# A change to a kernel

A Trainium2 kernel in Tile. Each change is traced through the code before it is run; then its result is given, and at the end why.

## The inputs

From the reference program:

~~~python
kernel_name = 'mk_conv_preact_d2_conv_nchw256_f8a961'
def setup_inputs(seed: int = 0):
    np.random.seed(seed)
    _w = jnp.asarray
    def _rec_inputs():
        import jax
        import jax.numpy as jnp
        _gk = jax.random.key(seed)
        x = -0.0002928 + 1 * jax.random.normal(jax.random.fold_in(_gk, 1), (4, 256, 64, 64), jnp.float32)
        return x
    x = _rec_inputs()
    def _L0_conv_setup():
        import jax, jax.numpy as jnp
        import numpy as np
        from jax import lax
        NUM_HEADS = 8
        HEAD_DIM = 32
        DIM = NUM_HEADS * HEAD_DIM
        SR = 2
        B, H, W = (4, 64, 64)
        key = jax.random.key(seed)
        ks = jax.random.split(key, 6)
        x = jax.random.normal(ks[0], (B, DIM, H, W), dtype=jnp.float32)
        Wq = jax.random.normal(ks[1], (DIM, DIM), dtype=jnp.float32) * (1.0 / np.sqrt(DIM))
        Wk = jax.random.normal(ks[2], (DIM, DIM, SR, SR), dtype=jnp.float32) * (1.0 / np.sqrt(DIM * SR * SR))
        Wv = jax.random.normal(ks[3], (DIM, DIM, SR, SR), dtype=jnp.float32) * (1.0 / np.sqrt(DIM * SR * SR))
        rel_h = jax.random.normal(ks[4], (1, NUM_HEADS, HEAD_DIM, 1, H // SR), dtype=jnp.float32)
        rel_w = jax.random.normal(ks[5], (1, NUM_HEADS, HEAD_DIM, W // SR, 1), dtype=jnp.float32)
        return {'x': x, 'Wq': Wq, 'Wk': Wk, 'Wv': Wv, 'rel_h': rel_h, 'rel_w': rel_w}
    _L0_conv_all = _L0_conv_setup()
    _L0_conv_in = {k: v for k, v in _L0_conv_all.items() if k in ('Wq', 'Wk', 'Wv', 'rel_h', 'rel_w', )}
    del _L0_conv_all
    def _L1_conv_setup():
        import jax, jax.numpy as jnp
        import numpy as np
        from jax import lax
        DIM = 256
        NUM_HEADS = 8
        AREA = 4
        HEAD_DIM = DIM // NUM_HEADS
        def _conv1x1(x, w, b):
            return jnp.einsum('bchw,oc->bohw', x, w) + b[None, :, None, None]
        def _dwconv7(x, w, b):
            y = lax.conv_general_dilated(x, w, window_strides=(1, 1), padding=[(3, 3), (3, 3)], dimension_numbers=('NCHW', 'OIHW', 'NCHW'), feature_group_count=x.shape[1])
            return y + b[None, :, None, None]
        key = jax.random.key(seed)
        ks = jax.random.split(key, 7)
        B, C, H, W = (4, DIM, 64, 64)
        x = jax.random.normal(ks[0], (B, C, H, W), dtype=jnp.float32)
        s = 0.02
        w_qkv = jax.random.normal(ks[1], (3 * C, C), dtype=jnp.float32) * s
        b_qkv = jnp.zeros((3 * C,), dtype=jnp.float32)
        w_pe = jax.random.normal(ks[2], (C, 1, 7, 7), dtype=jnp.float32) * s
        b_pe = jnp.zeros((C,), dtype=jnp.float32)
        w_proj = jax.random.normal(ks[3], (C, C), dtype=jnp.float32) * s
        b_proj = jnp.zeros((C,), dtype=jnp.float32)
        return {'x': x, 'w_qkv': w_qkv, 'b_qkv': b_qkv, 'w_pe': w_pe, 'b_pe': b_pe, 'w_proj': w_proj, 'b_proj': b_proj}
    _L1_conv_all = _L1_conv_setup()
    _L1_conv_in = {k: v for k, v in _L1_conv_all.items() if k in ('w_qkv', 'b_qkv', 'w_pe', 'b_pe', 'w_proj', 'b_proj', )}
    del _L1_conv_all
    return {
        "x": x,
        "L0_conv_Wq": _L0_conv_in["Wq"],
        "L0_conv_Wk": _L0_conv_in["Wk"],
        "L0_conv_Wv": _L0_conv_in["Wv"],
        "L0_conv_rel_h": _L0_conv_in["rel_h"],
        "L0_conv_rel_w": _L0_conv_in["rel_w"],
        "L1_conv_w_qkv": _L1_conv_in["w_qkv"],
        "L1_conv_b_qkv": _L1_conv_in["b_qkv"],
        "L1_conv_w_pe": _L1_conv_in["w_pe"],
        "L1_conv_b_pe": _L1_conv_in["b_pe"],
        "L1_conv_w_proj": _L1_conv_in["w_proj"],
        "L1_conv_b_proj": _L1_conv_in["b_proj"],
    }
~~~

## The kernel

This version passes the check below. Parts that the changes do not touch are left out, as marked.

~~~python
from collections import deque
from contextlib import ExitStack
import concourse.bass as bass
import concourse.tile as tile
from concourse import mybir
from concourse.masks import make_identity
from concourse._compat import with_exitstack
FP = mybir.dt.float32
I32 = mybir.dt.int32
AF = mybir.ActivationFunctionType
ALU = mybir.AluOpType
AX = mybir.AxisListType
P = 128
B, C, HH, WW = 4, 256, 64, 64
N = HH * WW
CT = C // P
NH, HD = 8, 32
NAREA = 4
TA = N // NAREA
RA = HH // NAREA
MK = 1024
NKT = MK // P
CH = 512
NCH = N // CH
RC = CH // WW
HALO = 3
RH = HH // 2
PW = WW + 2 * HALO
RP = RA + 2 * HALO
XP = WW + 8
BAND = HH // 2 + 2 * HALO
BROWS = 42
TC = 8
NTAP = 49
EPS = 1e-5
SCALE = HD ** -0.5
MAX_STEPS = [[0, 1], [2, 3], [4], [5], [6], [7], [], []]
LIMIT = 1e25
BLOCKS = [("A", b) for b in range(B)] + [("B", b) for b in range(B)]
UNITS = 2 * NCH
# ... lines 41 to 58 left out
):
    nc = tc.nc
    V, S, G, T = nc.vector, nc.scalar, nc.gpsimd, nc.tensor
    const = ctx.enter_context(tc.tile_pool(name="const", bufs=1))
    pool = ctx.enter_context(tc.tile_pool(name="work", bufs=1))
    psum = ctx.enter_context(tc.tile_pool(name="psum", bufs=1, space=bass.MemoryType.PSUM))
    dram = ctx.enter_context(tc.tile_pool(name="dram", bufs=1, space=bass.MemoryType.DRAM))
    xv = x.rearrange("b (t p) n -> b p t n", p=P)
    ov = out.rearrange("b (t p) n -> b p t n", p=P)
    xmid = [[dram.tile([P, CT, CH], FP, name=f"xmid_{b}_{c}") for c in range(NCH)] for b in range(B)]
    attd = [[dram.tile([P, CT, CH], FP, name=f"attd_{b}_{c}") for c in range(NCH)] for b in range(B - 1)]
    vals = dram.tile([HH + 2 * HALO + BROWS - BAND, C, B, XP], FP, name="vals")
    conv = dram.tile([C, B, N], FP, name="conv")
    bands = dram.tile([C // TC, 9, BROWS + HH // 2 - 1, TC], FP, name="bands")
    def chunk_tile(name):
        return pool.tile([P, CT, CH], FP, tag="chunk", name=name, bufs=6)
    def load_chunk(b, c, name):
        xc = chunk_tile(f"{name}_{b}_{c}")
        nc.sync.dma_start(xc, xv[b][:, :, c * CH : (c + 1) * CH])
        return xc
    first = [pool.tile([P, CT, CH], FP, tag="p", name=f"first_{c}", bufs=10) for c in range(NCH)]
    for c in range(NCH):
        nc.sync.dma_start(first[c], xv[0][:, :, c * CH : (c + 1) * CH])
    wq0_sb = const.tile([P, CT, C], FP, name="wq0_sb")
    wk0_sb = const.tile([P, CT, 4, C], FP, name="wk0_sb")
    wv0_sb = const.tile([P, CT, 4, C], FP, name="wv0_sb")
    wqkv_sb = const.tile([P, CT, 3, C], FP, name="wqkv_sb")
    wp_sb = const.tile([P, CT, C], FP, name="wp_sb")
# ... lines 87 to 89 left out
    relh_sb = const.tile([P, CT, 32], FP, name="relh_sb")
    relw_sb = const.tile([P, CT, 32], FP, name="relw_sb")
# ... lines 92 to 95 left out
    bqkv_sb = const.tile([P, 3, CT], FP, name="bqkv_sb")
    nc.sync.dma_start(bqkv_sb, bqkv.rearrange("k (t p) -> p k t", p=P))
    bpe_sb = const.tile([P, CT], FP, name="bpe_sb")
    nc.sync.dma_start(bpe_sb, bpe.rearrange("(t p) -> p t", p=P))
    bproj_sb = const.tile([P, CT], FP, name="bproj_sb")
    nc.sync.dma_start(bproj_sb, bproj.rearrange("(t p) -> p t", p=P))
    bpv_sb = const.tile([P, CT], FP, name="bpv_sb")
    V.tensor_add(bpv_sb, bpe_sb, bqkv_sb[:, 2, :])
    gmat = const.tile([P, P // 8, 8], FP, name="gmat")
# ... lines 105 to 114 left out
    neghalf = const.tile([P, CT], FP, name="neghalf")
    G.memset(neghalf, -0.5)
    ones = const.tile([P, HD], FP, name="ones")
    G.memset(ones, 1.0)
    eps = const.tile([P, 1], FP, name="eps")
    G.memset(eps, EPS)
    vouts = [const.tile([P, CT, RC, XP], FP, name=f"vout_{n}") for n in range(2)]
    for vout in vouts:
        G.memset(vout, 0.0)
    sums = const.tile([P, 2, len(BLOCKS) * UNITS], FP, name="sums")
    def product(out, lhsT, rhs, start, stop):
        for i in range(4):
            cols = slice(HD * i, HD * i + HD)
            T.matmul(out[cols, :], lhsT=lhsT[:, cols], rhs=rhs, start=start, stop=stop)
    def ps_pair(name):
        return psum.tile([P, 2, CH], FP, tag="s", name=name, bufs=3)
    def ps_side(name):
        return psum.tile([P, CH], FP, tag="side", name=name, bufs=1)
    plan = {}
    def at(g, j, f):
        g, j = g + int(j // NKT), int(j % NKT)
        plan.setdefault((g, j), []).append(f)
    side = deque()
    def task(parts, f, *args):
        side.append([parts, f(*args)])
    def advance():
        side[0][0] -= 1
        try:
            next(side[0][1])
        except StopIteration:
            assert side[0][0] == 0
            side.popleft()
    def need(made, key):
        while key not in made:
            advance()
        return made[key]
    stats, norms = {}, {}
    def stats_of(key):
        if key not in stats:
            stats[key] = pool.tile([P, CT, NCH, 6], FP, tag="st", name=f"st_{key[0]}{key[1]}", bufs=2)
        return stats[key]
    def plan_norm(key, g, j):
        name = f"{key[0]}{key[1]}"
        made = {}
        def aggregate():
            for tag, cols in (("mv", 2), ("gmean", 1), ("dev", 1), ("gvar", 1)):
                shape = [P, CT, cols] if cols > 1 else [P, CT]
                made[tag] = pool.tile(shape, FP, tag=tag, name=f"{tag}_{name}", bufs=2)
            mv = made["mv"]
            for t in range(CT):
                V.bn_aggr(out=mv[:, t, :], in_=stats[key][:, t].rearrange("p c s -> p (c s)"))
        def means():
            mv, mean, dev = made["mv"], made["gmean"], made["dev"]
            ps = ps_pair(f"gm_{name}")[:, 0, :CT]
            T.matmul(ps, lhsT=gmat, rhs=mv[:, :, 0], start=True, stop=True)
            S.copy(mean, ps)
            V.tensor_sub(dev, mv[:, :, 0], mean)
            V.tensor_mul(dev, dev, dev)
            V.tensor_add(dev, dev, mv[:, :, 1])
        def variances():
            ps = ps_pair(f"gv_{name}")[:, 0, :CT]
            T.matmul(ps, lhsT=gmat, rhs=made["dev"], start=True, stop=True)
            S.activation(made["gvar"], ps, AF.Identity, bias=eps)
            norm = pool.tile([P, 2, CT], FP, tag="norm", name=f"norm_{name}", bufs=8)
            shift, rstd = norm[:, 0, :], norm[:, 1, :]
            G.tensor_tensor(rstd, made["gvar"], neghalf, ALU.pow)
            G.tensor_tensor(shift, made["gmean"], rstd, ALU.mult)
            G.tensor_scalar(shift, shift, -1.0, None, ALU.mult)
            norms[key] = shift, rstd
        at(g, j, aggregate)
        at(g, j + 1, means)
        at(g, j + 3, variances)
    def normalize(key, dst, src, t):
        shift, rstd = norms[key]
        S.activation(dst, src, AF.Identity, bias=shift[:, t : t + 1], scale=rstd[:, t : t + 1])
    qs, ks, vs, atts, dens, avs = {}, {}, {}, {}, {}, {}
    def k_tile(key):
        return pool.tile([P, 2, MK], FP, tag="k", name="k_" + "_".join(map(str, key)), bufs=2)
    def v_tile(key):
        return pool.tile([P, NKT, C], FP, tag="v", name="v_" + "_".join(map(str, key)), bufs=2)
    def scores(unit, j):
        q, k = unit[1](), unit[2]()
        p = [pool.tile([P, 2, CH], FP, tag="p", name="p", bufs=10) for _ in range(2)]
        pairs = [ps_pair("s"), ps_pair("s")]
        for h in range(4):
            rows = slice(HD * h, HD * h + HD)
            T.matmul(
                pairs[h // 2][:, h % 2, :], lhsT=k[rows, unit[0], j * P : (j + 1) * P], rhs=q[rows, :],
                start=True, stop=True,
            )
        for i in range(2):
            S.activation(p[i], pairs[i], AF.Exp, scale=SCALE)
        return p
    def weighted(unit, j, p, av):
        v = unit[3]()
        for h in range(4):
            T.matmul(
                av[HD * h : HD * h + HD, :], lhsT=v[:, j, unit[0] * P + HD * h : unit[0] * P + HD * h + HD],
                rhs=p[h // 2][:, h % 2, :], start=(j == 0), stop=(j == NKT - 1),
            )
    def divisors(g, p):
        dens[g] = ps_pair("den")[:, 0, :]
        for h in range(4):
            T.matmul(
                dens[g][HD * h : HD * h + HD, :], lhsT=ones, rhs=p[h // 2][:, h % 2, :], start=True, stop=True,
            )
    def divide(g, unit):
        den_sb = pool.tile([P, CH], FP, tag="den", name="den_sb", bufs=1)
        few = pool.tile([P, 2, CH // HD], FP, tag="few", name="few", bufs=2)
        rows = dram.tile([4, CH], FP, tag="rows", name=f"rows_{g}", bufs=4)
        S.copy(den_sb, dens.pop(g))
        if g == len(units) - 1:
            rb = pool.tile([P, CH], FP, tag="p", name="rb", bufs=10)
            V.reciprocal(rb, den_sb)
            V.tensor_mul(unit[4]()[:, unit[0], :], avs.pop(g), rb)
            V.tensor_reduce(sums[:, 0, g : g + 1], den_sb, AX.X, ALU.add)
            V.tensor_reduce(sums[:, 1, g : g + 1], rb, AX.X, ALU.add)
            return
        nc.sync.dma_start(rows, den_sb[0:P:HD, :])
        nc.sync.dma_start(few[:, 0, :], rows.rearrange("h (q n) -> (h q) n", n=CH // HD))
        made = {}
        def reciprocals():
            rb = made["rb"] = pool.tile([P, CH], FP, tag="rb", name="rb", bufs=1)
            recs = dram.tile([4, CH], FP, tag="recs", name=f"recs_{g}", bufs=4)
            V.reciprocal(few[:, 1, :], few[:, 0, :])
            V.tensor_reduce(sums[:, :, g], few, AX.X, ALU.add)
            nc.sync.dma_start(recs.rearrange("h (q n) -> (h q) n", n=CH // HD), few[:, 1, :])
            for h in range(4):
                nc.sync.dma_start(rb[HD * h : HD * h + HD, :], recs[h : h + 1, :].to_broadcast([HD, CH]))
        def multiply():
            V.tensor_mul(unit[4]()[:, unit[0], :], avs.pop(g), made["rb"])
        at(g + 1, 5, reciprocals)
        at(g + 2, 1, multiply)
    def att_of(key):
        if key not in atts:
            atts[key] = pool.tile([P, CT, CH], FP, tag="att", name="att_" + "_".join(map(str, key)), bufs=1)
        return atts[key]
    def plan_a(b, u, prep):
        key = ("A", b)
        early = prep - (5 if b > 1 else 0)
        areas = {}
        seen = {}
        def look(c):
            seen[c] = first[c] if b == 0 else load_chunk(b, c, "xs")
        def add_stats(c):
            for t in range(CT):
                V.bn_stats(out=stats_of(key)[:, t, c, :], in_=seen[c][:, t, :])
        taps = {}
        def load(a):
            areas[a] = [first[2 * a + half] if b == 0 else load_chunk(b, 2 * a + half, "xa") for half in range(2)]
        def make_taps(a):
            h = pool.tile([P, CT, TA], FP, tag="h", name=f"taps_{b}_{a}", bufs=3)
            taps[a] = h.rearrange("p t (u w n) -> p t u w n", u=2, w=2)
            for half, part in enumerate(areas.pop(a)):
                pixels = part.rearrange("p t (i u j w) -> p t u w i j", u=2, w=2, j=32)
                for t in range(CT):
                    for i in range(2):
                        normalize(
                            key,
                            taps[a][:, t, i, :, P * half : P * half + P].rearrange("p w (i j) -> p w i j", j=32),
                            pixels[:, t, i], t,
                        )
        def make_k(a, qd):
            if "k" not in taps:
                taps["k"] = k_tile(key)
            k, ps = taps["k"], ps_side(f"k0ps_{b}_{a}_{qd}")[:, :256]
            for n in range(8):
                t, i, w = n // 4, n // 2 % 2, n % 2
                product(
                    ps, lhsT=wk0_sb[:, t, 2 * i + w, qd * P : (qd + 1) * P], rhs=taps[a][:, t, i, w],
                    start=(n == 0), stop=(n == 7),
                )
                if n % 2 and n < 7:
                    yield
            S.copy(k[:, qd, a * 256 : (a + 1) * 256], ps)
            if a == NAREA - 1:
                rows = k[:, qd, :].rearrange("p (i j) -> p i j", j=32)
                V.tensor_add(rows, rows, relh_sb[:, qd : qd + 1, :].to_broadcast([P, 32, 32]))
                V.tensor_add(rows, rows, relw_sb[:, qd, :].unsqueeze(2).to_broadcast([P, 32, 32]))
                if qd == 1:
                    ks[key] = k
        def make_v(a, m):
            if "v" not in taps:
                taps["v"] = v_tile(key)
            v, ps = taps["v"], ps_side(f"v0ps_{b}_{a}_{m}")[:, :C]
            for n in range(8):
                t, i, w = n // 4, n // 2 % 2, n % 2
                product(
                    ps, lhsT=taps[a][:, t, i, w, m * P : (m + 1) * P], rhs=wv0_sb[:, t, 2 * i + w, :],
                    start=(n == 0), stop=(n == 7),
                )
                if n % 2 and n < 7:
                    yield
            S.copy(v[:, 2 * a + m, :], ps)
            if a == NAREA - 1 and m == 1:
                vs[key] = v
        for c in range(NCH):
            at(early + c // 2, 4 * (c % 2), lambda c=c: look(c))
            at(early + c // 2, 4 * (c % 2) + 3, lambda c=c: add_stats(c))
        plan_norm(key, early + 4, 1)
        for a in range(NAREA):
            g = early + 5.5 + (prep + 14 - early - 5.5) / NAREA * a
            at(0, int(NKT * (g - 0.8)), lambda a=a: load(a))
            at(0, int(NKT * (g - 0.3)), lambda a=a: make_taps(a))
            for n in range(2):
                at(0, int(NKT * (g + 0.6 * n)), lambda a=a, n=n: task(4, make_k, a, n))
                at(0, int(NKT * (g + 0.6 * n + 1.2)), lambda a=a, n=n: task(4, make_v, a, n))
        xcs, hqs, made_q = {}, {}, {}
        def fetch(c):
            hqs[c] = load_chunk(b, c, "hq")
        def norm_chunk(c):
            for t in range(CT):
                normalize(key, hqs[c][:, t, :], hqs[c][:, t, :], t)
        def make_q(c, qd):
            if qd == 0:
                made_q[c] = pool.tile([P, 2, CH], FP, tag="q", name=f"q0_{b}_{c}", bufs=2)
            hq, ps = hqs[c], ps_side(f"q0ps_{b}_{c}_{qd}")
            for t in range(CT):
                product(
                    ps, lhsT=wq0_sb[:, t, qd * P : (qd + 1) * P], rhs=hq[:, t, :], start=(t == 0), stop=(t == CT - 1)
                )
                if t == 0:
                    yield
            S.copy(made_q[c][:, qd, :], ps)
            if qd == 1:
                qs["A", b, c] = made_q.pop(c)
                hqs.pop(c)
        def load_residual(c):
            xcs[c] = load_chunk(b, c, "xc")
        def add_residual(c):
            V.tensor_add(xcs[c], xcs[c], atts["A", b, c])
        def store_chunk(c):
            xc = xcs.pop(c)
            for t in range(CT):
                V.bn_stats(out=stats_of(("B", b))[:, t, c, :], in_=xc[:, t, :])
            nc.sync.dma_start(xmid[b][c], xc)
        for c in range(NCH):
            g = u + 2 * c
            at(g - 3, 4, lambda c=c: fetch(c))
# ... lines 354 to 365 left out
                lambda n=n: att_of(("A", b, n // 2)),
            )
            for n in range(UNITS)
        ]
    def plan_b(b, u):
        key = ("B", b)
        hs = {}
        def load(a):
            hs[a] = pool.tile([P, CT, TA], FP, tag="h", name=f"h1_{b}_{a}", bufs=3)
            for half in range(2):
                nc.sync.dma_start(hs[a][:, :, half * CH : (half + 1) * CH], xmid[b][2 * a + half])
        def norm(a):
            for t in range(CT):
                normalize(key, hs[a][:, t, :], hs[a][:, t, :], t)
        kvs = {}
        def make_k(a, qd, half):
            if qd == 0 and half == 0:
                kvs["k"] = k_tile(("B", b, a))
            k, ps = kvs["k"], ps_side(f"k1ps_{b}_{a}_{qd}_{half}")
            for t in range(CT):
                product(
                    ps, lhsT=wqkv_sb[:, t, 1, qd * P : (qd + 1) * P],
                    rhs=hs[a][:, t, half * CH : (half + 1) * CH], start=(t == 0), stop=(t == CT - 1),
                )
                if t == 0:
                    yield
            S.activation(
                k[:, qd, half * CH : (half + 1) * CH], ps, AF.Identity, bias=bqkv_sb[:, 1, qd : qd + 1]
            )
            if qd == 1 and half == 1:
                ks["B", b, a] = k
        def make_v(a, n):
            if n == 0:
                kvs["v"] = v_tile(("B", b, a))
            v, ps = kvs["v"], ps_side(f"v1ps_{b}_{a}_{n}").rearrange("p (m c) -> p m c", m=2)
            for m in range(2):
                kt = 2 * n + m
                for t in range(CT):
                    product(
                        ps[:, m, :], lhsT=hs[a][:, t, kt * P : (kt + 1) * P],
                        rhs=wqkv_sb[:, t, 2, :], start=(t == 0), stop=(t == CT - 1),
                    )
                if m == 0:
                    yield
            S.copy(v[:, 2 * n : 2 * n + 2, :], ps)
            if n == 3:
                vs["B", b, a] = v
        def make_q(c, qd):
            if qd == 0:
                kvs["q"] = pool.tile([P, 2, CH], FP, tag="q", name=f"q1_{b}_{c}", bufs=2)
            q, ps = kvs["q"], ps_side(f"q1ps_{b}_{c}_{qd}")
            for t in range(CT):
                product(
                    ps, lhsT=wqkv_sb[:, t, 0, qd * P : (qd + 1) * P],
                    rhs=hs[c // 2][:, t, (c % 2) * CH : (c % 2 + 1) * CH],
                    start=(t == 0), stop=(t == CT - 1),
                )
                if t == 0:
                    yield
            S.activation(q[:, qd, :], ps, AF.Identity, bias=bqkv_sb[:, 0, qd : qd + 1])
            if qd == 1:
                qs["B", b, c] = q
        for a in range(NAREA):
            g = u + 4 * a
            at(g - 6, 3, lambda a=a: load(a))
            at(g - 5, 2, lambda a=a: norm(a))
            for n in range(4):
                at(g - 4, 1 + 4 * n, lambda a=a, n=n: task(2, make_k, a, n // 2, n % 2))
                at(g - 2, 1 + 3 * n, lambda a=a, n=n: task(2, make_v, a, n))
        for c in range(NCH):
            for qd in range(2):
                at(u + 2 * c - 2, 4, lambda c=c, qd=qd: task(2, make_q, c, qd))
        rest, made_x = {}, {}
        def store_att(c):
            nc.sync.dma_start(attd[b][c], atts.pop(("B", b, c)))
        def load_rest(c):
            cv = chunk_tile(f"cv_{b}_{c}")
            nc.sync.dma_start(cv, conv[:, b, c * CH : (c + 1) * CH].rearrange("(t p) n -> p t n", p=P))
            att = None
            if b < B - 1:
                att = chunk_tile(f"at_{b}_{c}")
                nc.sync.dma_start(att, attd[b][c])
            rest[c] = cv, att
        def add_conv(c):
            cv, att = rest[c]
            if att is None:
                att = atts["B", b, c]
            for t in range(CT):
                V.scalar_tensor_tensor(cv[:, t, :], cv[:, t, :], bpv_sb[:, t : t + 1], att[:, t, :], ALU.add, ALU.add)
        def project(c, to):
            cv, ps = rest[c][0], ps_side(f"ops_{b}_{c}_{to}")
            if to == 0:
                made_x[c] = chunk_tile(f"xm_{b}_{c}")
                nc.sync.dma_start(made_x[c], xmid[b][c])
            for t in range(CT):
                product(
                    ps, lhsT=wp_sb[:, t, to * P : (to + 1) * P], rhs=cv[:, t, :], start=(t == 0), stop=(t == CT - 1)
                )
                if t == 0:
                    yield
            xm = made_x[c]
            V.scalar_tensor_tensor(xm[:, to, :], ps, bproj_sb[:, to : to + 1], xm[:, to, :], ALU.add, ALU.add)
            if to == 1:
                rest.pop(c)
                nc.sync.dma_start(ov[b][:, :, c * CH : (c + 1) * CH], made_x.pop(c))
        for c in range(NCH):
            g, j = u + 2 * c + 3, 2
            if b < B - 1:
                at(g, j + 1, lambda c=c: store_att(c))
                g, j = 0, int(NKT * (late + spread * (b * NCH + c)))
            else:
                at(g, j, lambda c=c: add_conv(c))
                for to in range(CT):
                    at(g, j, lambda c=c, to=to: task(2, project, c, to))
                g, j = g - 1, 4
            at(g, j, lambda c=c: load_rest(c))
            if b < B - 1:
                at(g, j + 4, lambda c=c: add_conv(c))
                for to in range(CT):
                    at(g, j + 5, lambda c=c, to=to: task(2, project, c, to))
        return [
            (
                n % 2,
                lambda n=n: need(qs, ("B", b, n // 2))[:, n % 2, :],
                lambda n=n: need(ks, ("B", b, n // 4)),
                lambda n=n: need(vs, ("B", b, n // 4)),
                lambda n=n: att_of(("B", b, n // 2)),
            )
            for n in range(UNITS)
        ]
    def plan_zeros(g):
        def zeros():
            zero = pool.tile([P, 8 * B * XP], FP, tag="rows", name="zero", bufs=2)
            V.memset(zero, 0.0)
            for lo, hi in ((0, 3), (67, 71), (71, 74)):
                nc.sync.dma_start(
                    vals[lo:hi].rearrange("r c b x -> (r c b x)").rearrange("(p n) -> p n", n=8 * B * XP),
                    zero[: (hi - lo) * C // 8],
                )
            flat = bands.rearrange("k x i c -> (k x i c)").rearrange("(p n) -> p n", p=P)
            nc.sync.dma_start(flat, zero[:, : flat.shape[1]])
        def taps():
            tap = pool.tile([NTAP, C], FP, tag="cout", name="tap", bufs=2)
            nc.sync.dma_start(tap, wpe.rearrange("c k -> k c"))
            for n in range(7):
                nc.sync.dma_start(
                    bands[:, :7, BAND - 1 - n, :].rearrange("k x c -> x k c"),
                    tap[7 * n : 7 * n + 7, :].rearrange("x (k c) -> x k c", c=TC),
                )
        at(g, 0, zeros)
        at(g, 2, taps)
    stored = {}
    def plan_values(b, c, start):
        made = {}
        def load():
            made["h"] = chunk_tile(f"hv_{b}_{c}")
            nc.sync.dma_start(made["h"], xmid[b][c])
        def norm():
            for t in range(CT):
                normalize(("B", b), made["h"][:, t, :], made["h"][:, t, :], t)
        def values(t):
            h, vout = made["h"], vouts[c % 2]
            ps = ps_side(f"vals_ps_{b}_{c}_{t}")
            for tt in range(CT):
                product(
                    ps, lhsT=wqkv_sb[:, tt, 2, t * P : (t + 1) * P], rhs=h[:, tt, :],
                    start=(tt == 0), stop=(tt == CT - 1),
                )
                if tt == 0:
                    yield
            S.activation(
                vout[:, t, :, HALO : HALO + WW], ps.rearrange("p (r w) -> p r w", w=WW), AF.Identity,
                bias=bqkv_sb[:, 2, t : t + 1],
            )
            if t == CT - 1:
                stored[b, c] = True
                for r in range(RC):
                    nc.sync.dma_start(
                        vals[HALO + HH - 1 - c * RC - r, :, b, :].rearrange("(t p) x -> p t x", p=P), vout[:, :, r, :]
                    )
        when = int(start * NKT)
        at(0, when, load)
        at(0, when + 5, norm)
        for t in range(CT):
            at(0, when + 7, lambda t=t: task(2, values, t))
    band_tiles = {}
    def plan_conv(n, start):
        made = {}
        def load():
            row, size = C * B * XP, 4 * B * XP
            need(stored, (B - 1, NCH - 1))
            made["x"] = xs = pool.tile([3 * BROWS, 2, 4, B, XP], FP, tag="rows", name=f"rows_{n}", bufs=2)
            for half in range(2):
                for s in range(3):
                    nc.sync.dma_start(
                        xs[s * BROWS : (s + 1) * BROWS, half].rearrange("p c b x -> p (c b x)")[:, : size - s],
                        bass.AP(
                            tensor=vals.tensor, offset=vals.offset + (1 - half) * (HH // 2) * row + n * size + s,
                            ap=[[row, BROWS], [1, size - s]],
                        ),
                    )
            k, part = divmod(4 * n, TC)
            if part == 0:
                band = band_tiles[k] = pool.tile([3 * BROWS, 3, HH // 2, TC], FP, tag="band", name=f"band_{k}", bufs=2)
                step = (BROWS + HH // 2 - 1) * TC
                for s in range(3):
                    nc.sync.dma_start(
                        band[s * BROWS : (s + 1) * BROWS].rearrange("p g y c -> p g (y c)"),
                        bass.AP(
                            tensor=bands.tensor, offset=bands.offset + (9 * k + s) * step,
                            ap=[[TC, BROWS], [3 * step, 3], [1, HH // 2 * TC]],
                        ),
                    )
        def convolve():
            xs, (k, part) = made.pop("x"), divmod(4 * n, TC)
            ps = ps_side(f"conv_ps_{n}").rearrange("p (i b x) -> p i b x", i=2, b=B)
            for i in range(2):
                for g in range(3):
                    for m in range(4):
                        c = 2 * (m // 2) + i
                        T.matmul(
                            ps[HD * m : HD * m + HD, i], lhsT=band_tiles[k][:, g, :, part + c],
                            rhs=xs[:, m % 2, c, :, 3 * g : 3 * g + WW], start=(g == 0), stop=(g == 2),
                        )
                    if (i, g) in ((0, 1), (1, 0)):
                        yield
            out = pool.tile([P, 2 * B, WW], FP, tag="cout", name=f"cout_{n}", bufs=2)
            S.copy(out, ps.rearrange("p i b x -> p (i b) x"))
            for ch in range(2):
                nc.sync.dma_start(
                    conv[4 * n + 2 * ch : 4 * n + 2 * ch + 2].rearrange("i b (y x) -> y (i b) x", x=WW),
                    out[HH * ch : HH * (ch + 1)],
                )
        when = int(start * NKT)
        at(0, when, load)
        at(0, when + 4, lambda: task(3, convolve))
    begin, pace = 70.5, 0.6
    late, spread = begin + pace * (C // 4) + 1.5, 0.6
    units = []
    ends = {}
    for i, (layer, b) in enumerate(BLOCKS):
        u = i * UNITS
        if layer == "A":
            units += plan_a(b, u, u - UNITS)
            ends[b] = u + UNITS
            plan_norm(("B", b), u + UNITS + 1, 7)
        else:
            units += plan_b(b, u)
    plan_zeros(2)
    for b in range(B):
        for c in range(NCH):
            plan_values(b, c, ends[b] + 1.8 + (0.4 if b == B - 1 else 2.3 if b < B - 2 else 1.8) * c)
    for n in range(C // 4):
        plan_conv(n, begin + pace * n)
    later, now = {}, [0]
    def soon(steps, f):
        later.setdefault(now[0] + steps, []).append(f)
    def do(g, j):
        for f in plan.pop((g, j), []):
            f()
    for g, j in sorted(k for k in plan if k[0] < 0):
        do(g, j)
        while side:
            advance()
    engines = mybir.EngineType
    ctx.enter_context(
        tc.manual_schedule(engines={engines.PE, engines.Activation, engines.DVE, engines.Pool, engines.SP})
    )
    def sum_up(g, j, ps):
        for i in range(2):
            if j:
                soon(1, lambda i=i: V.tensor_add(ps[0][i], ps[0][i], ps[j][i]))
        if j == NKT - 1:
            soon(2, lambda: divisors(g, ps[0]))
            soon(2, lambda: divide(g, units[g]))
    before = None
    last = len(units) * NKT
    while now[0] < last or plan or later or side:
        g, j = divmod(now[0], NKT)
        if now[0] < last:
            if j == 0:
                ps = {}
            ps[j] = scores(units[g], j)
        do(g, j)
        if before is not None:
            weighted(*before)
            if j == 0:
                avs[g - 1] = pool.tile([P, CH], FP, tag="av", name="av_sb", bufs=2)
                S.copy(avs[g - 1], before[3])
        waiting = sum(n for n, _ in side)
        for _ in range(min(waiting, 1 + (waiting > 8) + (waiting > 20) - (j == 1))):
            advance()
        before = None
        if now[0] < last:
            if j == 0:
                av = psum.tile([P, CH], FP, tag="av", name="av", bufs=1)
            sum_up(g, j, ps)
            before = units[g], j, ps[j], av
        for f in later.pop(now[0], []):
            f()
        now[0] += 1
    within = pool.tile([P, 2 * len(units)], FP, tag="p", name="within", bufs=10)
    V.tensor_scalar(within, sums.rearrange("p k g -> p (k g)"), LIMIT, None, ALU.is_le)
    least = pool.tile([P, 1], FP, tag="least", name="least", bufs=1)
    V.tensor_reduce(least, within, AX.X, ALU.min)
    ps = ps_pair("count")[0:1, 0, 0:1]
    T.matmul(ps, lhsT=least, rhs=ones[:, 0:1], start=True, stop=True)
    V.tensor_scalar(bad, ps, -1.0, float(P), ALU.mult, ALU.add)
class PairUnit:
    def __init__(self, group, qd, s):
        self.group, self.qd, self.s = group, qd, s
@with_exitstack
def general_path(
    ctx: ExitStack,
    tc: tile.TileContext,
    x: bass.AP,
    wq0: bass.AP,
    wk0: bass.AP,
    wv0: bass.AP,
    relh: bass.AP,
    relw: bass.AP,
    wqkv: bass.AP,
    bqkv: bass.AP,
    wpe: bass.AP,
    bpe: bass.AP,
    wproj: bass.AP,
    bproj: bass.AP,
    out: bass.AP,
):
    nc = tc.nc
    V, S, G, T = nc.vector, nc.scalar, nc.gpsimd, nc.tensor
    const = ctx.enter_context(tc.tile_pool(name="gconst", bufs=1))
    pool = ctx.enter_context(tc.tile_pool(name="gwork", bufs=1))
    psum = ctx.enter_context(tc.tile_pool(name="gpsum", bufs=1, space=bass.MemoryType.PSUM))
    xv = x.rearrange("b (t p) n -> b p t n", p=P)
    ov = out.rearrange("b (t p) n -> b p t n", p=P)
    def load_x(b):
        tiles = []
        for a in range(NAREA):
            xt = pool.tile([P, CT, TA], FP, tag="x", name=f"x_{a}", bufs=5)
            nc.sync.dma_start(xt, xv[bass.ds(b, 1)].rearrange("o p t n -> p (o t) n")[:, :, a * TA : (a + 1) * TA])
            tiles.append(xt)
        return tiles
    wq0_sb = const.tile([P, CT, C], FP, name="wq0_sb")
    wk0_sb = const.tile([P, CT, 4, C], FP, name="wk0_sb")
    wv0_sb = const.tile([P, CT, 4, C], FP, name="wv0_sb")
    wqkv_sb = const.tile([P, CT, 3, C], FP, name="wqkv_sb")
    wp_sb = const.tile([P, CT, C], FP, name="wp_sb")
    S.dma_start(wk0_sb, wk0.rearrange("(t p) k o -> p t k o", p=P))
    S.dma_start(wv0_sb, wv0.rearrange("(t p) k o -> p t k o", p=P))
    S.dma_start(wq0_sb, wq0.rearrange("(t p) o -> p t o", p=P))
    relh_sb = const.tile([P, CT, 32], FP, name="relh_sb")
    relw_sb = const.tile([P, CT, 32], FP, name="relw_sb")
    S.dma_start(relh_sb, relh.rearrange("(t p) j -> p t j", p=P))
    S.dma_start(relw_sb, relw.rearrange("(t p) j -> p t j", p=P))
    G.dma_start(wqkv_sb, wqkv.rearrange("(t p) k o -> p t k o", p=P))
    G.dma_start(wp_sb, wproj.rearrange("(t p) o -> p t o", p=P))
    wpe_sb = const.tile([P, CT, 49], FP, name="wpe_sb")
    G.dma_start(wpe_sb, wpe.rearrange("(t p) k -> p t k", p=P))
    bqkv_sb = const.tile([P, 3, CT], FP, name="bqkv_sb")
    G.dma_start(bqkv_sb, bqkv.rearrange("k (t p) -> p k t", p=P))
    bpe_sb = const.tile([P, CT], FP, name="bpe_sb")
    G.dma_start(bpe_sb, bpe.rearrange("(t p) -> p t", p=P))
    bproj_sb = const.tile([P, CT], FP, name="bproj_sb")
    G.dma_start(bproj_sb, bproj.rearrange("(t p) -> p t", p=P))
    bv_row = const.tile([1, C], FP, name="bv_row")
    G.dma_start(bv_row, bqkv[2:3, :])
    ident = const.tile([P, P], FP, name="ident")
    make_identity(nc, ident)
    gmat = const.tile([P, P // 8, 8], FP, name="gmat")
    G.memset(gmat, 0.125)
    G.affine_select(
        out=gmat, in_=gmat, compare_op=ALU.is_ge, fill=0.0, base=0,
        pattern=[[-8, P // 8], [0, 8]], channel_multiplier=1,
    )
    G.affine_select(
        out=gmat, in_=gmat, compare_op=ALU.is_ge, fill=0.0, base=7,
        pattern=[[8, P // 8], [0, 8]], channel_multiplier=-1,
    )
    gmat = gmat.rearrange("p g e -> p (g e)")
    neghalf = const.tile([P, CT], FP, name="neghalf")
    G.memset(neghalf, -0.5)
    ones_row = const.tile([1, P], FP, name="ones_row")
    G.memset(ones_row, 1.0)
    def ps_small(name):
        return psum.tile([P, CH], FP, tag="m", name=name, bufs=1)
    def ps_wide(name):
        return psum.tile([P, 2, CH], FP, tag="s", name=name, bufs=3)
    def ps_any(name, wide):
        return ps_wide(name)[:, 0, :] if wide else ps_small(name)
    bv_bc = const.tile([P, C], FP, name="bv_bc")
    bv_ps = ps_small("bv_ps")
    T.matmul(bv_ps[:, :C], lhsT=ones_row, rhs=bv_row, start=True, stop=True)
    V.tensor_copy(bv_bc, bv_ps[:, :C])
    def stats_tile(name):
        return pool.tile([P, CT, 2 * NAREA, 6], FP, tag="st", name=name, bufs=2)
    def add_stats(st, xt, a, half):
        for t in range(CT):
            V.bn_stats(out=st[:, t, 2 * a + half, :], in_=xt[:, t, half * CH : (half + 1) * CH])
    def group_stats(st, name):
        mv = pool.tile([P, CT, 2], FP, tag="mv", name=f"mv_{name}", bufs=2)
# ... lines 767 to 770 left out
        mean = pool.tile([P, CT], FP, tag="gmean", name=f"gmean_{name}", bufs=2)
        V.tensor_copy(mean, mean_ps[:, :CT])
        dev = pool.tile([P, CT], FP, tag="dev", name=f"dev_{name}", bufs=2)
# ... lines 774 to 778 left out
        var = pool.tile([P, CT], FP, tag="gvar", name=f"gvar_{name}", bufs=2)
        V.tensor_scalar_add(var, var_ps[:, :CT], EPS)
        rstd = pool.tile([P, CT], FP, tag="rstd", name=f"rstd_{name}", bufs=2)
        G.tensor_tensor(rstd, var, neghalf, ALU.pow)
        return mean, rstd
    def normed(xtiles, mean, rstd, r0, r1, name):
        h = pool.tile([P, CT, RP * WW], FP, tag="h", name=f"h_{name}", bufs=2)
        for a in range(NAREA):
            lo, hi = max(r0, a * RA), min(r1, (a + 1) * RA)
            if lo < hi:
                for t in range(CT):
# ... lines 790 to 796 left out
    def pair_tiles(tag, cols, bufs, name):
        return [pool.tile([P, cols], FP, tag=tag, name=f"{name}_{s}", bufs=bufs) for s in range(2)]
    def k_tiles(name):
        tiles = pair_tiles("k", MK, 6, name)
        for kt in tiles:
            G.memset(kt[32:33, :], 1.0)
            G.memset(kt[96:97, :], 1.0)
        return tiles
    def v_tile(name):
        v = pool.tile([P, NKT, NH // 2, 3, HD], FP, tag="v", name=name, bufs=2)
        for kt in range(NKT):
            G.memset(v[:, kt, :, 1, :], 1.0)
        return v
    def by_head_pairs(ap):
        return ap.rearrange("p (g e d) -> p g e d", e=2, d=HD)
    def spread_heads(tiles, cols, ps, bias):
        for i in range(4):
            dst = tiles[i % 2][64 * (i // 2) : 64 * (i // 2) + 32, cols]
            rows = slice(32 * i, 32 * i + 32)
            if bias is None:
                (S.copy if i < 2 else V.tensor_copy)(dst, ps[rows, :])
            elif i < 2:
                S.activation(dst, ps[rows, :], AF.Identity, bias=bias[rows, :])
            else:
                V.tensor_scalar_add(dst, ps[rows, :], bias[rows, :])
    def project_heads(tiles, cols, w, h, hcols, bias, name, wide=False):
        ps = ps_any(name, wide)
        for t in range(CT):
            T.matmul(ps, lhsT=w[:, t, :], rhs=h[:, t, hcols], start=(t == 0), stop=(t == CT - 1))
        spread_heads(tiles, cols, ps, bias)
    def max_item(u, n):
        qt, half = n // 2, n % 2
        if n == 0:
            u.mx = pool.tile([P, 4, 2, 2], FP, tag="mx", name="mx", bufs=2)
# ... lines 831 to 839 left out
    def max_join(u):
        u.nm = pool.tile([P, 4, 2], FP, tag="nm", name="nm", bufs=2)
        V.tensor_reduce(u.nm, u.mx, AX.X, ALU.max, negate=True)
    def max_rows(u):
        ps = ps_small("nm_rows")
        for i in range(2):
            r = 32 + 64 * i
            for qt in range(4):
                T.matmul(
                    ps[r : r + 1, qt * P : (qt + 1) * P],
                    lhsT=u.nm[:, qt, i : i + 1], rhs=ident, start=True, stop=True,
                )
            S.copy(u.q[r : r + 1, :], ps[r : r + 1, :])
    def probs(u, kt):
        s = ps_wide("s_exp")
        for i in range(2):
            rows = slice(64 * i, 64 * i + 33)
            T.matmul(
                s[:, i, :], lhsT=u.k[rows, kt * P : (kt + 1) * P], rhs=u.q[rows, :],
                start=True, stop=True,
            )
        p = pool.tile([P, 2, CH], FP, tag="p", name="p", bufs=3)
        S.activation(p, s, AF.Exp, scale=SCALE)
        return p
    def weighted(u, av, kt, p):
        for i in range(2):
            T.matmul(
                av[64 * i : 64 * i + 64, :], lhsT=u.v[:, kt, 2 * u.qd + i, u.s : u.s + 2, :],
                rhs=p[:, i, :], start=(kt == 0), stop=(kt == NKT - 1),
            )
    def divide(u, av):
        rc = pool.tile([P, CH], FP, tag="rc", name="rc", bufs=2)
        for i in range(2):
            o = slice(64 * i + 32 * u.s, 64 * i + 32 * u.s + 32)
            d = slice(64 * i + 32 - 32 * u.s, 64 * i + 64 - 32 * u.s)
            V.reciprocal(rc[o, :], av[d, :])
            row = 32 * (u.s + 2 * i)
            V.tensor_mul(u.att[row : row + 32, u.qd, :], av[o, :], rc[o, :])
    def attend(groups, side):
        units = [PairUnit(g, g % 2, s) for g in range(len(groups)) for s in range(2)]
        def open_unit(u):
            q, k, u.v_of, u.att_of = groups[u.group]()
            u.q, u.k = q[u.s], k[u.s]
        open_unit(units[0])
        for n in range(8):
            max_item(units[0], n)
        max_join(units[0])
        max_rows(units[0])
        for ui, u in enumerate(units):
            nx = units[ui + 1] if ui + 1 < len(units) else None
            u.v, u.att = u.v_of(), u.att_of()
            av = psum.tile([P, CH], FP, tag="av", name="av", bufs=1)
# ... lines 892 to 912 left out
            weighted(u, av, NKT - 1, before)
            divide(u, av)
    def att_tile(name):
        return pool.tile([P, CT, CH], FP, tag="att", name=name, bufs=3)
    def layer0(b, xs):
# ... lines 918 to 924 left out
        for a in range(NAREA):
            h = pool.tile([P, CT, RP * WW], FP, tag="h", name=f"h_0kv_{a}", bufs=2)
# ... lines 927 to 934 left out
            for qd in range(2):
# ... lines 936 to 942 left out
                kp = pool.tile([P, CH], FP, tag="rc", name="kp", bufs=2)
# ... lines 944 to 963 left out
        def make_h(a):
            hs[a] = normed(xs, mean, rstd, a * RA, (a + 1) * RA, f"0_{a}")
        def make_q(g, wide=False):
            c, qd = g // 2, g % 2
            qs[g] = pair_tiles("q", CH, 4, f"q0_{g}")
            project_heads(
                qs[g], slice(0, CH), wq0_sb[:, :, qd * P : (qd + 1) * P], hs[c // 2],
                slice((c % 2) * CH, (c % 2 + 1) * CH), None, f"q0ps_{g}", wide,
            )
        def att_of(c):
            if c not in atts:
                atts[c] = att_tile(f"att0_{c}")
            return atts[c]
        def add_residual(c):
            a, half = c // 2, c % 2
            xc = xs[a][:, :, half * CH : (half + 1) * CH]
            G.tensor_tensor(xc, xc, atts[c], ALU.add)
        def finish(c):
            add_stats(st1, xs[c // 2], c // 2, c % 2)
# ... lines 983 to 1000 left out
    def layer1(b, xs, st):
        mean, rstd = group_stats(st, f"1")
        hs, qs, ks, vs, atts, pads, accs = {}, {}, {}, {}, {}, {}, {}
        def rows_of(a):
            return max(0, a * RA - HALO), min(HH, (a + 1) * RA + HALO)
        def make_h(a):
            hs[a] = normed(xs, mean, rstd, *rows_of(a), f"1_{a}")
        def own(a, c0, n):
            off = (a * RA - rows_of(a)[0]) * WW + c0
            return slice(off, off + n)
        def make_q(g, wide=False):
            a, half, qd = g // 4, g // 2 % 2, g % 2
            qs[g] = pair_tiles("q", CH, 4, f"q1_{g}")
            project_heads(
                qs[g], slice(0, CH), wqkv_sb[:, :, 0, qd * P : (qd + 1) * P], hs[a],
                own(a, half * CH, CH), bqkv_sb[:, 0, qd : qd + 1], f"q1ps_{g}", wide,
            )
        def make_k(a, qd, half, wide=False):
            if half == 0:
                ks[a, qd] = k_tiles(f"k1_{a}_{qd}")
            project_heads(
                ks[a, qd], slice(half * CH, (half + 1) * CH), wqkv_sb[:, :, 1, qd * P : (qd + 1) * P],
                hs[a], own(a, half * CH, CH), bqkv_sb[:, 1, qd : qd + 1],
                f"k1ps_{a}_{qd}_{half}", wide,
            )
# ... lines 1026 to 1040 left out
        def make_pad(a, t):
            r0, r1 = rows_of(a)
            pad = pool.tile([P, RP, PW], FP, tag=f"pad{t}", name=f"pad_{a}_{t}", bufs=1)
            pads[a, t] = pad
            G.memset(pad, 0.0)
            for lo in range(r0, r1, 8):
                hi = min(lo + 8, r1)
                n = (hi - lo) * WW
                ps = ps_small(f"pad_ps_{a}_{t}_{lo}")
# ... lines 1050 to 1061 left out
        def tap(a, n):
            dy, dx = n // 7, n % 7
            if n == 0:
                for t in range(CT):
                    accs[a, t] = pool.tile([P, TA], FP, tag=f"acc{t}", name=f"acc_{a}_{t}", bufs=1)
# ... lines 1067 to 1074 left out
            tmp = pool.tile([P, TA], FP, tag="tmp", name="tmp", bufs=2)
            S.activation(tmp.rearrange("p (r w) -> p r w", w=WW), src[1], AF.Copy, scale=w[1])
            G.tensor_tensor(accs[a, 1], accs[a, 1], tmp, ALU.add)
        def att_of(c):
            if c not in atts:
                atts[c] = att_tile(f"att1_{c}")
            return atts[c]
# ... lines 1082 to 1140 left out
def two_attention_layers(tc: tile.TileContext, *args: bass.AP):
    nc = tc.nc
    with tc.tile_pool(name="verdict", bufs=1) as pool:
        bad = pool.tile([1, 1], I32, name="bad")
        direct_path(tc, *args, bad)
        count = nc.values_load(
            bad, min_val=0, max_val=P, skip_runtime_bounds_check_because="a count of partitions"
        )
        with tc.If(count > 0):
            general_path(tc, *args)
# ... lines 1151 to 1153 left out
):
# ... lines 1155 to 1173 left out
    args = [
        nc.dram_tensor(f"in_{k}", v.shape, mybir.dt.from_np(v.dtype), kind="ExternalInput").ap()
        for k, v in given.items()
    ]
    args.append(nc.dram_tensor("out_0", (B, C, N), FP, kind="ExternalOutput").ap())
# ... lines 1179 to 1183 left out
~~~

## The check

Each version is built for the chip and then run in the instruction-level simulator with its race detector on. The run must end, and the outputs must be finite and agree with the reference within bounds. A version can fail by a data race, a semaphore race, a deadlock, NaN or inf, wrong values, a read of memory that it has not written, or a refusal by the build. The simulator fills memory that was never written with NaN and refuses most reads of bytes that still belong to an earlier tile. Tile gives a tile its slot at its first write; tiles of one tag take their slots in the order in which the code first writes them, while other ready work may be reordered; a deadlock over slots is found when the kernel is built.

## Change 1, to the kernel above

~~~diff
--- before.py
+++ after.py
@@ -243,8 +243,8 @@
                 nc.sync.dma_start(rb[HD * h : HD * h + HD, :], recs[h : h + 1, :].to_broadcast([HD, CH]))
         def multiply():
             V.tensor_mul(unit[4]()[:, unit[0], :], avs.pop(g), made["rb"])
-        at(g + 1, 5, reciprocals)
-        at(g + 2, 1, multiply)
+        at(g + 1, 6, reciprocals)
+        at(g + 2, 2, multiply)
     def att_of(key):
         if key not in atts:
             atts[key] = pool.tile([P, CT, CH], FP, tag="att", name="att_" + "_".join(map(str, key)), bufs=1)
@@ -469,7 +469,7 @@
                 rest.pop(c)
                 nc.sync.dma_start(ov[b][:, :, c * CH : (c + 1) * CH], made_x.pop(c))
         for c in range(NCH):
-            g, j = u + 2 * c + 3, 2
+            g, j = u + 2 * c + 3, 3
             if b < B - 1:
                 at(g, j + 1, lambda c=c: store_att(c))
                 g, j = 0, int(NKT * (late + spread * (b * NCH + c)))
@@ -636,8 +636,8 @@
             if j:
                 soon(1, lambda i=i: V.tensor_add(ps[0][i], ps[0][i], ps[j][i]))
         if j == NKT - 1:
-            soon(2, lambda: divisors(g, ps[0]))
-            soon(2, lambda: divide(g, units[g]))
+            soon(3, lambda: divisors(g, ps[0]))
+            soon(3, lambda: divide(g, units[g]))
     before = None
     last = len(units) * NKT
     while now[0] < last or plan or later or side:
@@ -653,7 +653,7 @@
                 avs[g - 1] = pool.tile([P, CH], FP, tag="av", name="av_sb", bufs=2)
                 S.copy(avs[g - 1], before[3])
         waiting = sum(n for n, _ in side)
-        for _ in range(min(waiting, 1 + (waiting > 8) + (waiting > 20) - (j == 1))):
+        for _ in range(min(waiting, 1 + (waiting > 8) + (waiting > 20) - (j == 2))):
             advance()
         before = None
         if now[0] < last:
~~~

### Trace

1. Hunks in order.
 - Hunk 1: `reciprocals` moves from (g+1,5) to (g+1,6) and `multiply` from (g+2,1) to (g+2,2). Tags: few, rb, recs, av, att.
 - Hunk 2: in `plan_b`, base j goes from 2 to 3. This moves `store_att`, and for b=3 `add_conv` and the `project` tasks.
 - Hunk 3: `divisors` and `divide` go from soon(2) to soon(3). Tags: s, p, den, few, rows.
 - Hunk 4: the side budget is cut at j==2 instead of j==1.

2. Placement of `divide`. `sum_up(g,7)` runs at now=8g+7, so soon(3) lands at 8g+10, which is (g+1,2). For g=0 that is step 10. The last add, soon(1), runs at (g+1,0), so every addition into ps[0] is issued before `divisors`. `g` and `ps` are parameters of `sum_up`, so the later `ps = {}` does not disturb the lambdas.

3. Are the dynamic plans still in the future? `divide(g)` runs at the end of (g+1,2) and plans (g+1,6) and (g+2,2). `plan.pop` has not reached either key. For g=127, `divide` takes the branch that returns early, at now=1026, while `later` keeps the loop alive. `avs[127]` was made at now=1024 by `if j == 0`. The name exists when popped.

4. Tag p, bufs=10. At (g+1,2) the live tiles are ps_g[0] (2), then ps_{g+1}[0], [1] and [2] (2 each), eight in all. ps_g[0] is last read by `divisors` at the end of that step. At (g+1,3) ps[1] has been used by `weighted` in step 2 and by its soon(1) add, so fewer are held. In the final `divide`, `rb` takes one slot when no scores remain. Ten suffice.

5. PSUM: tag s is three slots of two banks, side is one bank and av one: 6+1+1=8 banks. `den` takes one s slot at the end of step 2 and `S.copy(den_sb, dens.pop(g))` follows at once. The next scores come after that copy in issue order, so no PE wait precedes its releasing ACT instruction.

6. Tag av, bufs=2: unit g's copy is made at (g+1,0) and read at (g+2,2). Unit g+1 takes the other slot at (g+2,0), and unit g+2 needs one at (g+3,0), after the read. Tag rb, bufs=1: filled at (g+1,6), read at (g+2,2), refilled at (g+2,6). few and den are also read before their next turn.

7. Does any B consumer read att too early? For chunk c, the second half is unit u+2c+1, multiplied at (u+2c+3,2). `store_att` is now at (u+2c+3,4) and b=3's `add_conv` at (u+2c+3,3), both after it. The next att is first written at (u+2c+4,2), after `atts.pop` or `add_conv`. For the last chunk of b=3 the consumer is at (129,3); unit 126 multiplies at (128,2) and unit 127 at 1026, also (128,2). All precede it.

8. `attd` reads: `late`=70.5+38.4+1.5=110.4. For b=2, c=7 the store is at group 113, and the load is at 110.4+0.6*23=124.2. `load_rest` for b=3 is at (g-1,4) with its own constants. Closed.

9. Block A's consumers `add_residual` and `store_chunk` are planned in left-out lines. They must follow the multiply at (u+2c+3,2). An entry planned at j=2 there would run before the dynamically appended multiply, because `plan` lists run in append order. The old code needs j of at least 2. The B norm's `aggregate` at (u+17,7) needs all stats, so the slot lies between 2 and 7. The printed lines do not settle which, so no fault is asserted.

10. Side budget: the new loop advances one more at j=1 and one fewer at j=2, usually equal by the end of step 2. Near a threshold it can fall one behind: with waiting 10, the old loop does 1 then 2, the new 2 then 0. Queries go through `need`, which advances until the tile exists, and tasks keep FIFO order, so ps_side tiles never interleave. For h, B area a loads at u+4a-6, while the last q task for area a-3 is queued at u+4a-12; one advance is small against that.

11. Legality: no new operand, shape or engine appears, and no space changes.

12. Weighing: the riskiest changed access is the att read after the later multiply. In B the shift to `g, j = u + 2 * c + 3, 3` closes it. In A it depends on an unseen slot, with five of six candidates safe. The printed lines show no failure, so a pass is forecast with that reservation.

Verdict before the run: it passes the check (chance of passing: 75 in 100).

### Result

The version passed the check. It also gave the right result on a Trainium2 chip.

## Why change 1 passed

A near version read memory that it had not written, or went out of bounds:

~~~text
RuntimeError: Attempt to read data for sbuf tensor att_B_3_0_26793 (id: 2868) accessed memory that's potentially conflicting with
  - att_B_2_7_26336 (line 250, id: 2816)
~~~

From that version to this one:

~~~diff
--- before.py
+++ after.py
@@ -470,5 +470,5 @@
                 nc.sync.dma_start(ov[b][:, :, c * CH : (c + 1) * CH], made_x.pop(c))
         for c in range(NCH):
-            g, j = u + 2 * c + 3, 2
+            g, j = u + 2 * c + 3, 3
             if b < B - 1:
                 at(g, j + 1, lambda c=c: store_att(c))
~~~

The tightest place is the last block's read of `att`. Hunk 1's `at(g + 2, 2, multiply)` puts the multiply of unit u+2c+1 at (u+2c+3, 2). `at` appends to a list and `do` runs that list in order. `add_conv` is entered while planning; `multiply` is appended later, from `divide`. At equal steps `add_conv` would therefore be issued first. For b=3, `g, j = u + 2 * c + 3, 3` puts it one step later, so both halves are written before the read.

The near version keeps j=2. For b=3, c=0 only unit u's half was written, at (u+2, 2). `add_conv`, the only reader of that tile in the printed code, then reads the t=1 half before its multiply. With `bufs=1` on tag `att`, those bytes still belong to `att_B_2_7`, as the message says. It names the tiles, not the reading instruction. Blocks with b below 3 were safe even there: `store_att` sat at j+1=3. The base kernel's j=2 worked because its multiply sat at step 1. The rule on stale bytes comes from the checker's terms and the message; the issue order comes from the code.

The trace in hindsight. The forecast was right. Step 7 decided it, placing the multiply at (u+2c+3, 2) and the `add_conv` of b=3 at step 3; step 9 states the append-order rule behind the near failure. Recounted: 8g+10 is (g+1, 2), the last divide is at 1026, `late` is 110.4, the load of b=2, c=7 is at 124.2 and its store at group 113. Step 12's "five of six candidates safe" was a guess over left-out lines; the pass settles that doubt in the simulator, and the right chip result agrees.

To carry over. When a callback that is appended at run time moves to a later step of such a plan, compare it with readers entered earlier for the same step, since these are issued first. Check the branch for the last block separately, because its reader may sit at another offset.
